# A change to a kernel

A Trainium2 kernel in raw Bass. Each change is traced through the code before it is run; then its result is given, and at the end why.

## The inputs

From the reference program:

~~~python
kernel_name = 'mk_decoder_preln_d2_seqx_r4_5f9f77'
~~~

The reference program's inputs, by name, type and shape:

~~~text
x: float32 [8, 112, 512]
ctx_2048: float32 [8, 375, 512]
mask_BxS2_ik0: int32 [8, 375]
mask_BxS2_bk0: bool [8, 375]
L0_attn_wq: float32 [512, 512]
L0_attn_bq: float32 [512]
L0_attn_wk: float32 [512, 512]
L0_attn_bk: float32 [512]
L0_attn_wv: float32 [512, 512]
L0_attn_bv: float32 [512]
L0_attn_wo: float32 [512, 512]
L0_attn_bo: float32 [512]
L0_xattn_Wq: float32 [512, 512]
L0_xattn_bq: float32 [512]
L0_xattn_Wk: float32 [512, 512]
L0_xattn_bk: float32 [512]
L0_xattn_Wv: float32 [512, 512]
L0_xattn_bv: float32 [512]
L0_xattn_Wo: float32 [512, 512]
L0_xattn_bo: float32 [512]
L0_xattn_ln_gamma: float32 [512]
L0_xattn_ln_beta: float32 [512]
L0_xattn_residual_scale: float32 []
L0_ffn_ln1_w: float32 [512]
L0_ffn_ln2_w: float32 [512]
L0_ffn_Wq: float32 [512, 4096]
L0_ffn_Wk: float32 [512, 512]
L0_ffn_Wv: float32 [512, 512]
L0_ffn_Wo: float32 [4096, 512]
L0_ffn_Wr: float32 [512, 32]
L0_ffn_expert_bias: float32 [32]
L0_ffn_Wg: float32 [32, 512, 256]
L0_ffn_Wu: float32 [32, 512, 256]
L0_ffn_Wd: float32 [32, 256, 512]
L0_ffn_Wsg: float32 [512, 256]
L0_ffn_Wsu: float32 [512, 256]
L0_ffn_Wsd: float32 [256, 512]
L1_attn_Wq: float32 [512, 512]
L1_attn_Wk: float32 [512, 512]
L1_attn_Wv: float32 [512, 512]
L1_attn_Wo: float32 [512, 512]
L1_attn_learnable_bias: float32 [32, 256]
L1_attn_softmax_offset: float32 [32]
L1_xattn_norm_w: float32 [512]
L1_xattn_wq: float32 [512, 512]
L1_xattn_wk: float32 [512, 512]
L1_xattn_wv: float32 [512, 512]
L1_xattn_wo: float32 [512, 512]
L1_xattn_wg: float32 [512, 512]
L1_ffn_w_gate: float32 [2048, 512]
L1_ffn_w_up: float32 [2048, 512]
L1_ffn_w_down: float32 [512, 2048]
~~~

## The kernel

This version passes the check below. Parts that the changes do not touch are left out, as marked.

~~~python
import math
from collections import namedtuple
from contextlib import ExitStack, contextmanager
import numpy as np
import concourse.bass as bass
from concourse import mybir
F32 = mybir.dt.float32
F32R = mybir.dt.float32r
BF16 = mybir.dt.bfloat16
I32 = mybir.dt.int32
U8 = mybir.dt.uint8
ALU = mybir.AluOpType
# ... lines 13 to 15 left out
B, S, D = 8, 112, 512
KC = D // P
T = B * S
NH = 2
HB = B // NH
HT = T // NH
S2 = 375
CK = 3
CW = S2 // CK
S2P = S2 + 1
NEG = -1.0e30
ROPE_BASE = 10000.0
E_MOE, TOPK, EI = 32, 8, 256
NC = EI // P
NP_ = 3
HP = P // 2
NHALF = B * S * TOPK // HP + E_MOE - 1
NBLK = (NHALF + 1) // 2
# ... lines 34 to 40 stand in the diff
SBUF_TOP = 229344
NT = T // P
ROWS_AT = SBUF_TOP - 4 * NT * D
GATE_AT = ROWS_AT - 4 * NT * D
PAIR = 4 * 2 * D
TROWS = (T // P + 1) * P
HR = D + E_MOE
EW = 2 * KC * EI + NC * D
FFN = 2048
NG = 4
GQ = 8
PW = EW // NP_
CONSTS = {}
_at = 0
for _name, _w in (("ident", P), ("halves", 2), ("causal", S),
# ... lines 56 to 79 left out
def ring_parts(b):
    at, left = b * S % RT, S
    while left:
        now = min(left, RT - at)
        yield slice(at, at + now), slice(S - left, S - left + now)
        at, left = (at + now) % RT, left - now
# ... lines 86 to 96 left out
class Early:
# ... lines 98 to 103 left out
    def load(self, sp, loaded):
        for src, raw in zip(self.srcs, self.raws):
            sp.dma_start(raw, src).then_inc(loaded, 16)
    def split_high(self, act, loaded, hi_done):
        act.wait_ge(loaded, 16 * len(self.raws))
        for raw, hi in zip(self.raws, self.his):
            act.activation(hi, raw, ACT.Copy).then_inc(hi_done, 1)
# ... lines 111 to 117 left out
class Norm:
    def __init__(self, nc, g, name, src, kind, eps2=0.0, w=None, keep=None, rows=None, ready=0, loads=(),
# ... lines 120 to 123 left out
        sem = self.stack.enter_context(semaphores(nc, name))
# ... lines 125 to 129 left out
        self.ahead, self.first = (), None
        (self.stats_done, self.aggr_done, self.var_done, self.rstd_done, self.h_done, self.ssq_done, self.ms_done,
         self.rrms_done, self.y_done, self.tr_done, self.hi_done, self.lo_done, self.early_in, self.early_hi,
         self.early_lo) = map(sem, ("stats", "aggr", "var", "rstd", "h", "ssq", "ms", "rrms", "y", "tr", "hi", "lo",
                                    "early_in", "early_hi", "early_lo"))
    def begin(self, ctx, early, ahead=(), first=None):
        ctx.enter_context(self.stack)
        self.early, self.ahead, self.first = early, ahead, first
# ... lines 138 to 176 left out
    def lead_high(self, act, b, bank):
        act.wait_ge(self.tr_done, b + 1)
        act.activation(self.lead_parts[0][:, :, tile(b)], bank[:, :].rearrange("p (k s) -> p k s", k=KC),
                       ACT.Copy).then_inc(self.hi_done, 1)
# ... lines 181 to 184 left out
    def sync(self, sp):
# ... lines 186 to 190 left out
        for dst, src, arrived in self.ahead:
# ... lines 192 to 241 left out
    def scalar(self, act):
        g = self.g
        def transposed_high(b):
            act.wait_ge(self.tr_done, b + 1)
            act.activation(g.hT_hi[:, :, tile(b)], g.bank[b][:, :].rearrange("p (k s) -> p k s", k=KC),
                           ACT.Copy).then_inc(self.hi_done, 1)
        if self.arrived:
            pieces = len(self.early.raws)
            act.wait_ge(self.arrived, 16 * pieces)
            for b in range(NT):
                if b < pieces:
                    act.activation(self.early.his[b], self.early.raws[b], ACT.Copy).then_inc(self.early_hi, 1)
# ... lines 254 to 274 left out
def project(nc, g, norm, name, w_dram, M, out, weights, bias=None, scale=None, rope=None, value=None, also=None,
            early=None, meanwhile=None, parts=None, spill=None, needs=None,
            halve=None, attend=None):
    with ExitStack() as ctx:
        def sb(n, shape, dt=F32):
            return ctx.enter_context(nc.sbuf_tensor(f"{name}_{n}", shape, dt))
        sem = ctx.enter_context(semaphores(nc, name))
        raw, w_hi, w_lo = weights
        if also:
            also_dram, also_raw, also_all_hi, also_all_lo, also_arrived = also
            AW = also_all_hi.shape[1] // (M // 2)
            also_in, also_hi, also_lo, also_seen = map(sem, ("also_in", "also_hi", "also_lo", "also_seen"))
        if early:
            early_in, early_hi, early_lo = map(sem, ("early_in", "early_hi", "early_lo"))
        raw_in = [sem("raw_in0"), sem("raw_in1")]
        hi_done, lo_done, mm_done, out_done = map(sem, ("hi", "lo", "mm", "out"))
        top = ROWS_AT if name == "f_k" else ROWS_AT - PAIR
        if rope:
# ... lines 293 to 295 left out
            swap_done, sin_done, cos_done = map(sem, ("swap", "sin", "cos"))
        if value:
# ... lines 298 to 300 left out
            v_in, v_set, v_hi_done, v_lo_done, v_mm, v_done, part_done = map(
                sem, ("v_in", "v_set", "v_hi", "v_lo", "v_mm", "v_done", "part"))
        assert nc.sbuf_base <= top, (name, nc.sbuf_base, top)
# ... lines 304 to 319 left out
        def _(sp):
# ... lines 321 to 330 left out
            def more_also(i):
                if also and not also_arrived:
                    sp.wait_ge(also_lo, i)
                    sp.dma_start(also_raw[:, :], also_dram[:, bass.ds(i * AW, AW)]).then_inc(also_in, 16)
# ... lines 335 to 346 left out
        def _(act):
            def split_high(i, u):
                act.wait_ge(raw_in[u], 16 * i)
                act.activation(w_hi[:, u, :], raw[:, u, :], ACT.Copy).then_inc(hi_done, 1)
            def also_part(i):
                return also_raw[:, bass.ds(i * AW, AW)] if also_arrived else also_raw[:, :]
            def body(i, last):
                if value and last and not attend:
                    act.wait_ge(v_in, 16)
                    act.activation(v_hi[:, :, :], v_raw[:, :, :], ACT.Copy).then_inc(v_hi_done, 1)
                for u in range(2):
# ... lines 358 to 360 left out
                    for t in range(NH if rope and not near else 0):
# ... lines 362 to 364 left out
                        act.activation(turned[0:64, r, :], g.bank[r][64:P, 0:HT], ACT.Copy).then_inc(swap_done, 1)
                        act.activation(turned[64:P, r, :], g.bank[r][0:64, 0:HT], ACT.Copy).then_inc(swap_done, 1)
                for k in value_chunks(i):
                    act.wait_ge(v_in, 16)
                    act.activation(v_hi[:, k, :], v_raw[:, k, :], ACT.Copy).then_inc(v_hi_done, 1)
                if also:
# ... lines 371 to 374 left out
                    act.activation(also_all_hi[:, bass.ds(i * AW, AW)], also_part(i), ACT.Copy).then_inc(also_hi, 1)
# ... lines 376 to 383 left out
            if parts:
                act.wait_ge(spill[2], 16)
                for b in range(B):
                    act.wait_ge(v_mm, b + 1)
                    act.activation(parts[0](b), g.bank[4 + b % 4][0:S, :], ACT.Copy).then_inc(part_done, 1)
            if halve:
                q_half, scales = halve
                act.wait_ge(out_done, 4 + KC * NH)
                for h in range(2):
                    act.activation(q_half[:, h], out[:, 0:KC, 0:S], ACT.Copy, scale=scales[:, h:h + 1]
# ... lines 394 to 399 left out
        def _(pool):
# ... lines 401 to 412 left out
            def body(i, last):
# ... lines 414 to 427 left out
                if also:
                    pool.wait_ge(also_hi, i + 1)
                    pool.sem_inc(also_seen, 1)
                    raw_part = also_raw[:, bass.ds(i * AW, AW)] if also_arrived else also_raw[:, :]
                    pool.tensor_tensor(also_all_lo[:, bass.ds(i * AW, AW)], raw_part,
                                       also_all_hi[:, bass.ds(i * AW, AW)].bitcast(F32), ALU.subtract).then_inc(also_lo, 1)
# ... lines 434 to 483 left out
        def _(pe):
# ... lines 485 to 508 left out
            if value and not attend:
                pe.wait_ge(v_lo_done, 1)
                rows, count = (P, NT) if heads is None else (S, B)
                for b in range(count):
                    if b >= 4:
                        pe.wait_ge(v_done, b - 3)
                    now = slice(b * rows, (b + 1) * rows)
                    for k in range(KC):
                        x = mm3(pe, g.bank[4 + b % 4][0:rows, :], g.hT_hi[:, k, now],
                                g.hT_lo[:, k, now], v_hi[:, k, :], v_lo[:, k, :], k == 0, k == KC - 1)
# ... lines 519 to 523 left out
def self_attention(nc, g, block, sem, v_lo_done, out_done, all_out, halves_done, name, low, x, qT, kT, v, v_parts, heads, scale,
# ... lines 525 to 551 left out
    (wo_in, q_done, s_done, sr_done, top_done, sub_done, exp_done, t_done, pT_done, pv_done, few_done, rT_mm,
     r_done, oT_done, y_done, add_done, bo_done, sink_set) = map(sem, (
# ... lines 554 to 557 left out
    assert at[0] <= ROWS_AT - PAIR, (name, at[0])
# ... lines 559 to 601 left out
    def _(act):
        def take_q(b):
            if b >= 2:
                act.wait_ge(s_done, SG * (b - 1))
            for i in range(2):
                act.activation(q_half[b % 2][:, i], qT[:, :, b * S:(b + 1) * S], ACT.Copy,
# ... lines 608 to 611 left out
        def turned(n, j):
# ... lines 613 to 615 left out
            act.activation(pT[:, j], ps_t[j % 2][0:NK, 0:4 * S].rearrange("p (h s) -> p h s", h=4), ACT.Copy
                           ).then_inc(pT_done, 1)
        def inverses(b):
# ... lines 619 to 621 left out
            act.activation(r_T[:, :, :], ps_y[:, 0:KC * S].rearrange("p (c s) -> p c s", c=KC), ACT.Copy
# ... lines 623 to 720 left out
    def _(pe):
        def scores(n):
            b = n // SG
            now = slice(b * S, (b + 1) * S)
# ... lines 725 to 732 left out
            for r, (c, i) in enumerate(rounds(n)):
                for j in range(4):
                    q = qT[head_rows(j), c, now] if SG == 1 else q_half[b % 2][head_rows(j), i, c, :]
                    s = pe.matmul(ps_s[j][0:S, r * S:(r + 1) * S], q, kT[head_rows(j), c, now], start=True, stop=True)
# ... lines 737 to 778 left out
        def project_v(b):
            now = slice(b * S, (b + 1) * S)
            for k in range(KC):
                y = mm3(pe, v_bank(b)[0:S, :], g.hT_hi[:, k, now], g.hT_lo[:, k, now], v_parts[0][:, k, :],
# ... lines 783 to 816 left out
def cross_attention(nc, g, name, x, qT, ctx_dram, context, w_hi, w_lo, wo_dram, kind, k_bias=None, v_bias=None,
# ... lines 818 to 821 left out
    with ExitStack() as ctx:
        def sb(n, shape, dt=F32):
            return ctx.enter_context(nc.sbuf_tensor(f"{name}_{n}", shape, dt))
        sem = ctx.enter_context(semaphores(nc, name))
# ... lines 826 to 834 left out
        (wo_in, c_in, c_hi_done, c_lo_done, kv_mm, kv_done, s_done, exp_done, pv_done, r_done, oT_done, y_done, rows_done,
         add_done) = map(sem, (
             "wo_in", "c_in", "c_hi", "c_lo", "kv_mm", "kv", "s", "exp", "pv", "r", "oT", "y", "rows", "add"))
        if clip:
            s_clip = sb("s_clip", [CW, 4, CK, S])
            p_sum = sb("p_sum", [CW, 2, 4, S])
            part_sum, p_sum_done, ones_done = map(sem, ("part_sum", "p_sum", "ones"))
# ... lines 842 to 846 left out
            clip_done, beta_done, st_done, mv_done, var_done, rstd_done, sc_done = map(
                sem, ("clip", "beta", "st", "mv", "var", "rstd", "sc"))
        else:
# ... lines 850 to 855 left out
            one_set, top_done, t_done, pT_done, rd_done, wide_done, rT_mm = map(
                sem, ("one", "top", "t", "pT", "rd", "wide", "rT_mm"))
        ps_s, ps_kv, ps_o, ps_y = g.bank[0:4], g.bank[4:6], g.bank[6], g.bank[7]
        assert nc.sbuf_base <= (ROWS_AT if clip else GATE_AT - 4 * EW), (name, nc.sbuf_base, ROWS_AT if clip else GATE_AT - 4 * EW)
# ... lines 860 to 918 left out
        def _(act):
            def split_high(b):
# ... lines 921 to 923 left out
                act.activation(c_hi[b % 2][:, :, :], c_raw[:, :, :], ACT.Copy).then_inc(c_hi_done, 1)
# ... lines 925 to 1289 left out
def group_attention(nc, g, name, x2, q, kT, v_parts, weights, wq_dram, wo_dram, rope, causal, refill):
# ... lines 1291 to 1297 left out
    with ExitStack() as ctx:
        def sb(n, shape, dt=F32):
            return ctx.enter_context(nc.sbuf_tensor(f"{name}_{n}", shape, dt))
        sem = ctx.enter_context(semaphores(nc, name))
# ... lines 1302 to 1316 left out
        (wh_done, wl_done, qm_done, swap_done, sin_done, cos_done, q_done) = map(sem, (
            "wh", "wl", "qm", "swap", "sin", "cos", "q"))
        (wo_in, wo_free, woh_done, wol_done) = map(sem, ("wo_in", "wo_free", "woh", "wol"))
        (s_done, sr_done, top_done, sub_done, exp_done, den_done, r_done, pn_done, t_done, ph_done, pT_done, pv_done, oh_done, ol_done,
         y_done, add_done) = map(sem, (
# ... lines 1322 to 1433 left out
        def _(act):
            def split_high(i):
# ... lines 1436 to 1439 left out
                act.activation(w_hi[:, i % 2, :], raw[:, i % 2, :], ACT.Copy).then_inc(wh_done, 1)
            def swap(i):
# ... lines 1442 to 1446 left out
                act.activation(turned[0:64, i % 2, :], ps_q[i % 2][64:P, 0:HT], ACT.Copy).then_inc(swap_done, 1)
                act.activation(turned[64:P, i % 2, :], ps_q[i % 2][0:64, 0:HT], ACT.Copy).then_inc(swap_done, 1)
            def output_weights(grp, half):
                for p in (2 * half, 2 * half + 1):
# ... lines 1451 to 1455 left out
                    act.activation(wo_hi[:, piece(p)], wo_raw[:, piece(p % 2)], ACT.Copy).then_inc(woh_done, 1)
# ... lines 1457 to 1459 left out
            def turned_rows(n, u):
# ... lines 1461 to 1463 left out
                act.activation(pT_hi[:, u], heads(score_bank(n, u)[0:S]), ACT.Copy).then_inc(ph_done, 1)
            def heads_high(n, u):
# ... lines 1466 to 1469 left out
                for k, to, at in parts_of(b):
                    o = act.activation(oT_hi[:, (NT * grp + k) % 2, 4 * u:4 * u + 4, to], heads(ps_o[u])[:, :, at], ACT.Copy)
# ... lines 1472 to 1494 left out
        def _(dve):
# ... lines 1496 to 1504 left out
            def put_q(i):
# ... lines 1506 to 1508 left out
                now = q[:, m, t * HT:(t + 1) * HT]
                dve.wait_ge(sin_done, i + 1)
                dve.wait_ge(cos_done, i + 1)
                dve.tensor_tensor(now, now, turned[:, i % 2, :], ALU.add).then_inc(q_done, 1)
# ... lines 1513 to 1587 left out
        def _(pe):
            def query(i):
# ... lines 1590 to 1595 left out
                for k in range(KC):
                    at = slice(k * P, (k + 1) * P)
                    now = slice(t * HT, (t + 1) * HT)
                    o = mm3(pe, ps_q[i % 2][:, 0:HT], w_hi[:, i % 2, at], w_lo[:, i % 2, at],
                            g.hT_hi[:, k, now], g.hT_lo[:, k, now], k == 0, k == KC - 1)
                o.then_inc(qm_done, 1)
            def scores(n):
                grp, b = divmod(n, B)
                now = slice(b * S, (b + 1) * S)
                pe.wait_ge(q_done, UG * grp + (GQ if b < HB else UG))
                for u in range(2):
# ... lines 1607 to 1610 left out
                    for j in range(4):
                        s = pe.matmul(score_bank(n, u)[0:S, j * S:(j + 1) * S], q[:, 4 * u + j, now], kT[:, grp, now],
# ... lines 1613 to 1649 left out
            for n in range(N):
# ... lines 1651 to 1662 left out
                for now in tiles_now:
                    out_rows(*now)
# ... lines 1665 to 1671 left out
def moe(nc, g, name, x, x_back, x2, w, wr_dram, bias, consts_dram, w_dram, rows_dram, sums_dram):
    with ExitStack() as ctx:
        def sb(n, shape, dt=F32):
            return ctx.enter_context(nc.sbuf_tensor(f"{name}_{n}", shape, dt))
        sem = ctx.enter_context(semaphores(nc, name))
# ... lines 1677 to 1688 left out
        assert NMCONST + KC * E_MOE + NT * TOPK >= HR
        assert 4 * (T + 5 * NT * E_MOE + 32) >= 4 * (2 * KC * P + 2 * D)
        bT = nc.alloc_sbuf_tensor_at(f"{name}_bT", [P, 2, KC, P], F32, offset=front_at)
        yb = nc.alloc_sbuf_tensor_at(f"{name}_yb", [P, 2, D], F32, offset=front_at + 4 * 2 * KC * P)
        y = sb("y", [P, NT, D])
        hT = sb("hT", [P, KC, T])
        shared = sb("shared", [P, EW])
        ring = sb("ring", [P, (RING + 1) * EW])
# ... lines 1697 to 1702 left out
        before = sb("before", [P, P], BF16)
# ... lines 1704 to 1711 left out
        row = sb("row", [P, NT, TOPK])
        ended = sb("ended", [E_MOE, 1])
        past = sb("past", [E_MOE, NHC], BF16)
        etab = sb("etab", [1, NHC], I32)
        used = sb("used", [E_MOE, 1])
        used16 = sb("used16", [E_MOE, 2], BF16)
        rank = sb("rank", [E_MOE, 1])
        ranked = sb("ranked", [E_MOE, E_MOE], BF16)
        id16 = sb("id16", [E_MOE, 2], BF16)
        ended16 = sb("ended16", [E_MOE, 2], BF16)
        rtab = sb("rtab", [1, NHC], I32)
        order = sb("order", [1, E_MOE], I32)
        ends = sb("ends", [1, E_MOE], I32)
        to_slot = sb("to_slot", [1, E_MOE])
        slots_at = sb("slots_at", [1, E_MOE], I32)
# ... lines 1727 to 1732 stand in the diff
        idx = sb("idx", [P, NBC], I32)
        upper_idx = sb("upper_idx", [HP, NBC], I32)
        rows = [sb(f"slot_rows{i}", [P, HR]) for i in range(NR - 1)]
        rows.append(nc.alloc_sbuf_tensor_at(f"{name}_slot_rows{NR - 1}", [P, HR], F32, offset=after_scores))
        zero = rows[2][:, :]
        silu = sb("silu", [P, 2, EI])
        prod = sb("prod", [P, 2, EI])
        aT = sb("aT", [P, 2, NC, P])
        ps_n, ps_r = g.bank[0:4], g.bank[4:6]
        ps_gu, ps_a, ps_d, ps_t = g.bank[0:2], g.bank[2], g.bank[3:5], g.bank[5:7]
        ps_c, ps_l = g.bank[5], g.bank[7]
        ps_pos = ps_c[:, 0:NT * E_MOE].rearrange("p (b e) -> p b e", b=NT)
        ps_cnt = ps_c[0:E_MOE, 256:258]
        ps_start = ps_c[:, 260:260 + 2 * E_MOE]
        ps_end = ps_c[0:E_MOE, 328:330]
# ... lines 1748 to 1754 left out
        def mconst(n):
            return mc[:, MCONSTS[n][0]:MCONSTS[n][0] + MCONSTS[n][1]]
        LOADS = (NT + 1) // 2
        (consts_in, wr_in, shared_in, ring_in, rows_set, tail_set, share_set, sums_set) = map(sem, (
            "consts_in", "wr_in", "shared_in", "ring_in", "rows_set", "tail_set", "share_set", "sums_set"))
        early_in = [sem(f"early_in{h}") for h in range(LOADS)]
        late_in = [sem(f"late_in{h}") for h in range(LOADS)]
        rows_in = [sem(f"rows_in{i}") for i in range(NR)]
        summed = [sem(f"summed{i}") for i in range(4)]
        odd_in, odd_first, odd_done = map(sem, ("odd_in", "odd_first", "odd"))
        (zero_set, c16_done, aggr_done, sq_done, ms_done, rrms_done, y_done, tr_done, hT_done, x_done) = map(sem, (
            "zero", "c16", "aggr", "sq", "ms", "rrms", "y", "tr", "hT", "x"))
        (sc_done, scT_done, sct_done, sig_done, step, pos_done, nb_step, start_done, key_step, etab_done,
         or_done, list_done, idx_done) = map(sem, (
             "sc", "scT", "sct", "sig", "step", "pos", "nb_step", "start", "key_step", "etab", "or",
# ... lines 1770 to 1776 stand in the diff
        STEP_MASK = 2 * NT + 2
        STEP_SHARE = 2 * NT + 6
        def sums_of(n):
            return n % 2 if n < NBLK - TAIL else 0
        def pairs_in(at, n):
            return sum(sums_of(m) == at for m in range(n))
        def load_even(e, i, into, arrived):
            e.wait_ge(summed[i], 16 * pairs_in(0, NBLK))
            for h in range(LOADS):
                to = min(2 * h + 2, NT)
                e.dma_start(into[:, 2 * h:to, :],
                            sums_dram[i][2 * h * P:to * P, :].rearrange("(b s) d -> s b d", s=P)
                            ).then_inc(arrived[h], 16)
        def unit_of(b):
            return b if b < FRONT else NBLK + b
        def added_by(u):
            return min(u + 1, FRONT) + max(u - FRONT - NBLK + 1, 0)
        @block.sync
        def _(sp):
# ... lines 1796 to 1809 left out
            for r in range(E_MOE):
                if r >= RING:
                    last = sp.value_load(ends[0:1, r - RING:r - RING + 1], min_val=0, max_val=NBLK)
                expert = sp.value_load(order[0:1, r:r + 1], min_val=0, max_val=E_MOE - 1)
                at = sp.value_load(slots_at[0:1, r:r + 1], min_val=0, max_val=RING * EW)
                if r:
                    sp.wait_ge(ring_in, 16 * r)
                if r >= RING:
                    sp.wait_ge(dn_done, last + FRONT)
                sp.dma_start(ring[:, bass.ds(at, EW)], w_dram[bass.ds(expert, 1)].squeeze(0)).then_inc(ring_in, 16)
            sp.wait_ge(ring_in, 16 * E_MOE)
# ... lines 1821 to 1823 left out
        def _(pool):
            def gather(n):
                if n >= NR:
                    pool.wait_ge(prod_done, FRONT + n - NR + 1)
                    pool.wait_ge(bt_done, n - NR + 1)
                pool.indirect_dma_start(rows[n % NR][:, :], None, rows_dram[:, :],
                                        bass.IndirectOffsetOnAxis(ap=idx[:, n:n + 1], axis=0)
                                        ).then_inc(rows_in[n % NR], 16)
            def scatter(n):
                pool.wait_ge(yb_done, n + 1)
                at = sums_of(n)
                for i, places in ((2 * at, idx[0:HP, n:n + 1]), (2 * at + 1, upper_idx[:, n:n + 1])):
                    if pairs_in(at, n):
                        pool.wait_ge(summed[i], 16 * pairs_in(at, n))
                    pool.indirect_dma_start(sums_dram[i][:, :], bass.IndirectOffsetOnAxis(ap=places, axis=0),
                                            yb[halves[i % 2], n % 2, :], None, compute_op=ALU.add).then_inc(summed[i], 16)
            pool.memset(zero, 0.0).then_inc(zero_set, 1)
            pool.wait_ge(ms_done, 1)
            pool.tensor_tensor(rrms[:, :], ms[:, :], g.const("power"), ALU.pow).then_inc(rrms_done, 1)
            pool.wait_ge(y_done, NT)
            pool.wait_ge(x_back, 16)
            for b in range(NT):
                pool.tensor_tensor(x[:, b, :], x[:, b, :], x2[:, b, :], ALU.add).then_inc(x_done, 1)
            pool.wait_ge(idx_done, 3)
            pool.wait_ge(rows_set, 16 * NT)
# ... lines 1849 to 1861 stand in the diff
            def silu_of(u):
                act.wait_ge(gu_done, u + 1)
                act.activation(silu[:, u % 2, :], ps_gu[u % 2][:, 0:EI], ACT.Silu).then_inc(silu_done, 1)
            def collect_a(u):
                act.wait_ge(at_done, u + 1)
                if u >= 2:
                    act.wait_ge(dn_done, u - 1)
                act.activation(aT[:, u % 2, :, :], ps_a[:, u % 2 * EI:(u % 2 + 1) * EI].rearrange("p (c s) -> p c s", c=NC),
                               ACT.Copy).then_inc(aT_done, 1)
            def collect_rows(n):
                act.wait_ge(bt_done, n + 1)
                if n >= 2:
                    act.wait_ge(gu_done, FRONT + n - 1)
                act.activation(bT[:, n % 2], ps_t[n % 2][:, :].rearrange("p (k s) -> p k s", k=KC),
                               ACT.Copy).then_inc(bT_done, 1)
            for b in range(NT):
                act.wait_ge(tr_done, b + 1)
                act.activation(hT[:, :, tile(b)], ps_n[b % 4][:, :].rearrange("p (k s) -> p k s", k=KC), ACT.Copy).then_inc(hT_done, 1)
            for t in range(NH):
                act.wait_ge(sc_done, t + 1)
                act.activation(scT[:, t * HT:(t + 1) * HT], ps_r[t][0:E_MOE, 0:HT], ACT.Copy).then_inc(scT_done, 1)
# ... lines 1883 to 1885 left out
            def weigh_blocks(b):
                act.wait_ge(ob_done, b + 1)
                act.activation(one_blk[:, b % 4], one_blk[:, b % 4].bitcast(F32), ACT.Copy,
                               scale=mconst("token")[:, b:b + 1]).then_inc(or_done, 1)
            silu_of(0)
            silu_of(1)
            collect_a(0)
            silu_of(2)
            collect_a(1)
            silu_of(3)
            collect_a(2)
            weigh_blocks(0)
            weigh_blocks(1)
            silu_of(4)
            for b in range(2, NT):
                weigh_blocks(b)
            def upper_slot(n):
                rank = act.value_load(rtab[0:1, 2 * n + 1:2 * n + 2], min_val=0, max_val=E_MOE - 1)
# ... lines 1904 to 1920 stand in the diff
                    act.wait_ge(summed[i], 16 * pairs_in(1, NBLK))
                    act.dma_start(into[:, :, :], sums_dram[i][0:T, :].rearrange("(b s) d -> s b d", b=NT)).then_inc(odd_in, 16)
# ... lines 1923 to 1946 stand in the diff
            collect_a(unit_of(FRONT))
            silu_of(unit_of(FRONT + 1))
            act.wait_ge(odd_done, NT)
            load_even(act, 1, x2, late_in)
            collect_a(unit_of(FRONT + 1))
        @block.vector
        def _(dve):
            def prod_shared(b):
                u = unit_of(b)
                dve.wait_ge(silu_done, u + 1)
                if u >= 2:
                    dve.wait_ge(at_done, u - 1)
                dve.tensor_tensor(prod[:, u % 2, :], ps_gu[u % 2][:, EI:2 * EI], silu[:, u % 2, :],
                                  ALU.mult).then_inc(prod_done, 1)
            def add_shared(b):
                u = unit_of(b)
                dve.wait_ge(dn_done, u + 1)
                dve.wait_ge(x_done, b + 1)
                if b >= FRONT:
# ... lines 1966 to 2006 left out
            def places():
# ... lines 2008 to 2037 left out
                dve.tensor_scalar(to_slot[:, :], ps_used[0:1, :], float(EW), None, ALU.mult).then_inc(tab_step, 1)
# ... lines 2039 to 2044 left out
                dve.tensor_scalar(slots_at[:, :], to_slot[:, :], float(RING * EW), None, ALU.add).then_inc(tabs_done, 1)
# ... lines 2046 to 2068 left out
            dve.tensor_copy(before[:, :], mconst("before")).then_inc(c16_done, 1)
# ... lines 2070 to 2088 left out
            add_shared(4)
            def prod_block(n):
                u = FRONT + n
                expert = [dve.value_load(etab[0:1, 2 * n + i:2 * n + i + 1], min_val=0, max_val=E_MOE - 1) for i in range(2)]
                dve.wait_ge(silu_done, u + 1)
                dve.wait_ge(at_done, u - 1)
                for i, now in enumerate(halves):
                    p = dve.scalar_tensor_tensor(prod[now, u % 2, :], ps_gu[u % 2][now, EI:2 * EI],
                                                 rows[n % NR][now, bass.ds(expert[i] + D, 1)], silu[now, u % 2, :],
                                                 ALU.mult, ALU.mult)
                p.then_inc(prod_done, 1)
            def collect_y(n):
                dve.wait_ge(dn_done, FRONT + n + 1)
                if n >= 2:
                    at = sums_of(n - 2)
                    dve.wait_ge(summed[2 * at], 16 * pairs_in(at, n - 1))
                    dve.wait_ge(summed[2 * at + 1], 16 * pairs_in(at, n - 1))
                dve.tensor_copy(yb[:, n % 2, :], ps_d[(FRONT + n) % 2][:, :]).then_inc(yb_done, 1)
            def collect_block(n):
                u = FRONT + n
                dve.wait_ge(at_done, u + 1)
                dve.wait_ge(dn_done, u - 1)
                dve.tensor_copy(aT[:, u % 2], ps_a[:, u % 2 * EI:(u % 2 + 1) * EI].rearrange("p (c s) -> p c s", c=NC)
                                ).then_inc(aT_done, 1)
            def add_odd(b):
                dve.wait_ge(odd_in, 32)
                dve.wait_ge(x_done, NT)
                if b < FRONT:
                    dve.wait_ge(add_done, b + 1)
# ... lines 2118 to 2130 stand in the diff
                dve.wait_ge(early_in[b // 2], 16)
                dve.tensor_tensor(x[:, b, :], x[:, b, :], y[:, b, :], ALU.add).then_inc(first_sum, 1)
            def add_last(b):
                dve.wait_ge(late_in[b // 2], 16)
                dve.wait_ge(first_sum, b + 1)
# ... lines 2136 to 2141 stand in the diff
            add_shared(5)
            for b in range(6):
                add_first(b)
            add_shared(6)
            add_first(6)
            for b in range(NT):
                add_last(b)
        @block.tensor
        def _(pe):
            def gate_up(u, b):
                if u >= 2:
                    pe.wait_ge(prod_done, u - 1)
                for k in range(KC):
                    at = 2 * EI * k
                    o = pe.matmul(ps_gu[u % 2][:, :], hT[:, k, tile(b)], shared[:, at:at + D],
                                  start=(k == 0), stop=(k == KC - 1))
                o.then_inc(gu_done, 1)
# ... lines 2159 to 2165 stand in the diff
                              start=(k == 0), stop=(k == KC - 1))
                    o = pe.matmul(ps_gu[u % 2][HP:P, :], bT[:, n % 2, k, HP:P], upper[:, n % 2, at:at + D],
                                  start=(k == 0), stop=(k == KC - 1))
                o.then_inc(gu_done, 1)
            def turn_a(u):
                pe.wait_ge(prod_done, u + 1)
                if u >= 2:
                    pe.wait_ge(aT_done, u - 1)
                for c in range(NC):
                    t = pe.transpose(ps_a[:, u % 2 * EI + c * P:u % 2 * EI + (c + 1) * P], prod[:, u % 2, tile(c)],
                                     g.const("ident"))
                t.then_inc(at_done, 1)
            def down_waits(u):
                pe.wait_ge(aT_done, u + 1)
                if u >= 2:
                    pe.wait_ge(add_done, added_by(u - 2))
                if u >= FRONT + 2:
                    pe.wait_ge(yb_done, min(u - FRONT - 1, NBLK))
# ... lines 2184 to 2190 stand in the diff
                              start=(c == 0), stop=(c == NC - 1))
                    o = pe.matmul(ps_d[u % 2][HP:P, :], aT[:, u % 2, c, HP:P], upper[:, n % 2, at:at + D],
                                  start=(c == 0), stop=(c == NC - 1))
                o.then_inc(dn_done, 1)
            def shared_up(b):
                gate_up(unit_of(b), b)
            def shared_down(b):
                u = unit_of(b)
                turn_a(u)
                down_waits(u)
                for c in range(NC):
                    at = 2 * KC * EI + c * D
                    o = pe.matmul(ps_d[u % 2][:, :], aT[:, u % 2, c, :], shared[:, at:at + D],
                                  start=(c == 0), stop=(c == NC - 1))
                o.then_inc(dn_done, 1)
# ... lines 2206 to 2259 left out
            shared_up(3)
            shared_down(2)
            lists(0)
            lists(1)
            shared_up(4)
            for b in range(2, NT):
                lists(b)
            shared_down(3)
            shared_down(4)
            def turn_rows(n):
                pe.wait_ge(rows_in[n % NR], 16 * (n // NR + 1))
                if n >= 2:
                    pe.wait_ge(bT_done, n - 1)
                for k in range(KC):
                    t = pe.transpose(ps_t[n % 2][:, k * P:(k + 1) * P], rows[n % NR][:, k * P:(k + 1) * P], g.const("ident"))
# ... lines 2275 to 2300 stand in the diff
                shared_down(b)
def experts(nc, g, norm, name, w_dram, E, x, a_hi, weights, out):
    U = NH * NC
    early_tiles, late_tiles = range(0, HT // P), range(HT // P, NT)
    with ExitStack() as ctx:
        def sb(n, shape, dt=F32):
            return ctx.enter_context(nc.sbuf_tensor(f"{name}_{n}", shape, dt))
        sem = ctx.enter_context(semaphores(nc, name))
        raw, w_hi, w_lo = weights
        silu = sb("silu", [P, NC, HT])
        prod = sb("prod", [P, NC, HT])
        a_lo = sb("a_lo", [P, 2, NC, T], F32R)
        ps_g, ps_u, ps_d = g.bank[0:2], g.bank[2:4], g.bank[4:8]
        (raw_in, hi_done, lo_done, gu_done, silu_done, prod_done, ah_done, al_done, d_done, acc_done,
         stored) = map(sem, ("raw_in", "hi", "lo", "gu", "silu", "prod", "ah", "al", "d", "acc", "stored"))
        block = ctx.enter_context(nc.Block())
        assert nc.sbuf_base <= GATE_AT - 4 * EW
        PR0, AC0, D0 = NC, NT, NT
# ... lines 2319 to 2333 left out
        def _(sp):
            def body(e, slot, first, last):
                if not first:
                    sp.wait_ge(norm.early_lo, NP_)
                    sp.wait_ge(lo_done, NP_ * e)
                    sp.dma_start(raw[:, :], w_dram[bass.ds(e, 1)].squeeze(0)).then_inc(raw_in, 16)
# ... lines 2340 to 2360 left out
        def _(act):
            def split_high(e, slot, i):
                if i == 0:
                    act.wait_ge(raw_in, 16 * e)
                act.activation(w_hi[:, slot, i * PW:(i + 1) * PW], raw[:, i * PW:(i + 1) * PW], ACT.Copy).then_inc(hi_done, 1)
            def body(e, slot, first, last):
                for n in range(U):
                    t, c = divmod(n, NC)
# ... lines 2369 to 2371 left out
                    act.activation(a_hi[:, slot, c, half(t)], prod[:, c, :], ACT.Copy).then_inc(ah_done, 1)
# ... lines 2373 to 2380 left out
        def _(dve):
# ... lines 2382 to 2385 left out
            def unit(e, slot, n):
                t, c = divmod(n, NC)
# ... lines 2388 to 2409 left out
        def _(pe):
            def gate_up(e, slot, n):
                t, c = divmod(n, NC)
                pe.wait_ge(prod_done, U * e + n + 1)
                for ps, base in ((ps_g, 0), (ps_u, KC * EI)):
                    for k in range(KC):
                        at = slice(base + k * EI + c * P, base + k * EI + (c + 1) * P)
# ... lines 2417 to 2425 left out
            def down(e, slot, tiles):
                for k in tiles:
                    pe.wait_ge(acc_done, bank_free(e, k))
                    for c in range(NC):
                        at = slice(2 * KC * EI + c * D, 2 * KC * EI + (c + 1) * D)
                        y = mm3(pe, ps_d[k % 4][:, :], a_hi[:, slot, c, tile(k)], a_lo[:, slot, c, tile(k)],
                                w_hi[:, slot, at], w_lo[:, slot, at], c == 0, c == NC - 1)
                    y.then_inc(d_done, 1)
            def body(e, slot, first, last):
# ... lines 2435 to 2451 left out
                pe.wait_ge(al_done, U * e + NC)
# ... lines 2453 to 2478 left out
def program(nc, a, out):
    with ExitStack() as ctx:
# ... lines 2481 to 2483 left out
        g.bank = [ctx.enter_context(nc.psum_tensor(f"bank{i}", [P, 512], F32)) for i in range(8)]
# ... lines 2485 to 2507 left out
        loaded = nc.alloc_semaphore("loaded")
# ... lines 2509 to 2511 left out
        x_kv_in, x_ctx_in, y_kv_in, y_ctx_in, b_bias_in, y_mask_in = (
            nc.alloc_semaphore(n) for n in ("x_kv_in", "x_ctx_in", "y_kv_in", "y_ctx_in", "b_bias_in", "y_mask_in"))
# ... lines 2514 to 2525 left out
        small_loads = [(pvec[:, :], a["pvec"], pvec_in), (x_mask[:, :], a["x_mask"], loaded), (y_mask[:, :], a["y_mask"], loaded),
                       (rows0[:, :], a["rows"][0:NROW0].partition_broadcast(P), loaded),
                       (rows[:, :], a["rows"][NROW0:NROW].partition_broadcast(P), loaded)]
        def small_parts(dve):
            dve.memset(g.ones[:, :], 1.0).then_inc(ready, 1)
            dve.wait_ge(loaded, 16 * 4)
# ... lines 2532 to 2545 left out
        def expert_weights(st, name, raw):
            return (raw,
                    st.enter_context(nc.sbuf_tensor(f"{name}_w_hi", [P, 2, EW], F32R)),
                    st.enter_context(nc.sbuf_tensor(f"{name}_w_lo", [P, 2, EW], F32R)))
# ... lines 2550 to 2593 left out
        with ExitStack() as st:
# ... lines 2595 to 2598 left out
            assert (nc.sbuf_base + 31) // 32 * 32 == f_raw_at
# ... lines 2600 to 2616 left out
        with ExitStack() as st:
            qk = st.enter_context(nc.sbuf_tensor("b_qk", [P, 2 * KC, T], F32))
            v = st.enter_context(nc.sbuf_tensor("b_v", [S, 2, 2 * D], F32))
            bias = st.enter_context(nc.sbuf_tensor("b_bias", [S, 32, S], F32))
# ... lines 2621 to 2624 left out
            with transposed(nc, g, "b"), value_parts(nc, "b") as v_parts, ExitStack() as w:
# ... lines 2626 to 2631 left out
                norm = Norm(nc, g, "b_norm", x, "ln", rows=norm_rows).begin(
                    w, first_pair(a["b_wqk"], weights),
                          ahead=[(bias[:, :, :], a["b_bias"], b_bias_in),
# ... lines 2635 to 2644 left out
        with ExitStack() as st:
# ... lines 2646 to 2658 left out
            z_raw = nc.alloc_sbuf_tensor_at("z_raw", [P, EW], F32, offset=GATE_AT - 4 * EW)
# ... lines 2660 to 2664 left out
        with ExitStack() as st:
            a_hi = st.enter_context(nc.sbuf_tensor("z_a_hi", [P, 2, NC, T], F32R))
            assert (nc.sbuf_base + 31) // 32 * 32 == z_hT_at
            with transposed(nc, g, "z", z_norm.lead_parts), ExitStack() as w:
                weights = expert_weights(w, "z", z_raw)
                z_norm.begin(w, first_expert(a["z_w"], weights))
                experts(nc, g, z_norm, "z_exp", a["z_w"], FFN // EI, x, a_hi, weights, out)
# ... lines 2672 to 2676 left out
def expert_rows(gate, up, down):
    e = gate.shape[0]
    gu = [w.reshape(e, KC, P, EI).transpose(0, 2, 1, 3).reshape(e, P, KC * EI) for w in (gate, up)]
    return np.concatenate(gu + [down.reshape(e, NC, P, D).transpose(0, 2, 1, 3).reshape(e, P, NC * D)], axis=2)
def routed_rows(gate, up, down):
    e = gate.shape[0]
    gu = np.stack([w.reshape(e, KC, P, EI) for w in (gate, up)], axis=3)
    gu = gu.transpose(0, 2, 1, 3, 4).reshape(e, P, 2 * KC * EI)
    return np.concatenate([gu, down.reshape(e, NC, P, D).transpose(0, 2, 1, 3).reshape(e, P, NC * D)], axis=2)
def packed(i):
# ... lines 2687 to 2747 left out
    o["z_w"] = expert_rows(*(i["L1_ffn_" + n].reshape(FFN // EI, EI, D).transpose(0, 2, 1) for n in ("w_gate", "w_up")),
                           i["L1_ffn_w_down"].T.reshape(FFN // EI, EI, D))
# ... lines 2750 to 2778 left out
~~~

## The check

Each version is built for the chip and then run in the instruction-level simulator with its race detector on. The run must end, and the outputs must be finite and agree with the reference within bounds. A version can fail by a data race, a semaphore race, a deadlock, NaN or inf, wrong values, a read of memory that it has not written, or a refusal by the build. The simulator fills memory that was never written with NaN and refuses most reads of bytes that still belong to an earlier tile.

## Change 1, to the kernel above

~~~diff
--- before.py
+++ after.py
@@ -34,7 +34,7 @@
 NBC = NBLK + NBLK % 2
 NHC = 2 * NBC
 RT = 3 * P
-NR = 4
+NR = 6
 TAIL = 10
 RING = 5
 FRONT = 5
@@ -1727,6 +1727,7 @@
         upper_at = (nc.sbuf_base + 31) // 32 * 32
         one_row = sb("one_row", [P, 4, TOPK, P], F32R)
         one_blk = sb("one_blk", [P, 4, TOPK, NBC], F32R)
+        assert NBLK % 2 == 0
         assert 4 * TOPK * (P + NBC) >= 2 * EW
         upper = nc.alloc_sbuf_tensor_at(f"{name}_upper", [P, 2, EW], F32, offset=upper_at)
         spare = sb("spare", [P, NBC])
@@ -1770,7 +1771,7 @@
              "list", "idx"))
         (gu_done, silu_done, prod_done, at_done, aT_done, dn_done, add_done) = map(sem, (
             "gu", "silu", "prod", "at", "aT", "dn", "add"))
-        (bt_done, bT_done, yb_done, upper_done) = map(sem, ("bt", "bT", "yb", "upper"))
+        (bt_done, bT_done, yb_done, upper_gate, upper_down) = map(sem, ("bt", "bT", "yb", "upper_gate", "upper_down"))
         (tab_step, rank_mm, tab_mm, tabs_done, ob_done, row_done, first_sum, total_sum) = map(sem, (
             "tab_step", "rank_mm", "tab_mm", "tabs", "ob", "row", "first_sum", "total_sum"))
         block = ctx.enter_context(nc.Block())
@@ -1849,13 +1850,16 @@
             pool.wait_ge(tail_set, 16)
             pool.wait_ge(share_set, 16)
             pool.wait_ge(sums_set, 64)
-            for n in range(3):
+            for n in range(4):
                 gather(n)
-            for n in range(NBLK):
-                if n + 3 < NBLK:
-                    gather(n + 3)
+            for n in range(0, NBLK, 2):
+                for ahead in (n + 4, n + 5):
+                    if ahead < NBLK:
+                        gather(ahead)
                 if n:
+                    scatter(n - 2)
                     scatter(n - 1)
+            scatter(NBLK - 2)
             scatter(NBLK - 1)
         @block.scalar
         def _(act):
@@ -1904,17 +1908,17 @@
                 slot = act.snap(rank % RING * EW)
                 act.wait_ge(ring_in, rank * 16 + 16)
                 return slot
-            def copy_upper_gate(n, slot):
+            def copy_upper_gate(n):
                 if n >= 2:
                     act.wait_ge(gu_done, FRONT + n - 1)
                 for i in range(2):
-                    act.activation(upper[:, n % 2, i * KC * EI:(i + 1) * KC * EI], ring[:, bass.ds(slot + i * KC * EI, KC * EI)],
-                                   ACT.Copy).then_inc(upper_done, 1)
-            def copy_upper_down(n, slot):
+                    act.activation(upper[:, n % 2, i * KC * EI:(i + 1) * KC * EI],
+                                   ring[:, bass.ds(slots[n] + i * KC * EI, KC * EI)], ACT.Copy).then_inc(upper_gate, 1)
+            def copy_upper_down(n):
                 if n >= 2:
                     act.wait_ge(dn_done, FRONT + n - 1)
-                act.activation(upper[:, n % 2, 2 * KC * EI:EW], ring[:, bass.ds(slot + 2 * KC * EI, NC * D)],
-                               ACT.Copy).then_inc(upper_done, 1)
+                act.activation(upper[:, n % 2, 2 * KC * EI:EW], ring[:, bass.ds(slots[n] + 2 * KC * EI, NC * D)],
+                               ACT.Copy).then_inc(upper_down, 1)
             def load_odd():
                 act.wait_ge(x_done, NT)
                 for i, into in ((2, y), (3, x2)):
@@ -1923,24 +1927,22 @@
             collect_a(3)
             act.wait_ge(tabs_done, 4)
             act.wait_ge(list_done, NT)
-            slot = upper_slot(0)
-            copy_upper_gate(0, slot)
+            slots = {0: upper_slot(0)}
+            copy_upper_gate(0)
             collect_a(4)
-            copy_upper_down(0, slot)
-            slot = upper_slot(1)
-            copy_upper_gate(1, slot)
+            slots[1] = upper_slot(1)
+            copy_upper_gate(1)
             collect_rows(0)
             collect_rows(1)
-            copy_upper_down(1, slot)
-            for n in range(NBLK):
-                if 1 <= n < NBLK - 1:
-                    slot = upper_slot(n + 1)
-                    copy_upper_gate(n + 1, slot)
-                silu_of(FRONT + n)
-                if 1 <= n < NBLK - 1:
-                    copy_upper_down(n + 1, slot)
-                if n + 2 < NBLK:
-                    collect_rows(n + 2)
+            for n in range(0, NBLK, 2):
+                for now in (n, n + 1):
+                    silu_of(FRONT + now)
+                    if now + 2 < NBLK:
+                        slots[now + 2] = upper_slot(now + 2)
+                        copy_upper_gate(now + 2)
+                        collect_rows(now + 2)
+                copy_upper_down(n)
+                copy_upper_down(n + 1)
                 if n == NBLK - TAIL + 2:
                     load_odd()
             silu_of(unit_of(FRONT))
@@ -2118,13 +2120,16 @@
                 dve.tensor_tensor(x[:, b, :], x[:, b, :], y[:, b, :], ALU.add).then_inc(odd_first, 1)
                 dve.wait_ge(odd_first, b + 1)
                 dve.tensor_tensor(x[:, b, :], x[:, b, :], x2[:, b, :], ALU.add).then_inc(odd_done, 1)
-            for n in range(NBLK):
+            for n in range(0, NBLK, 2):
                 prod_block(n)
+                prod_block(n + 1)
                 if n:
+                    collect_y(n - 2)
                     collect_y(n - 1)
                 collect_block(n)
-                if n >= NBLK - 3:
-                    for b in range(3 * (n - NBLK + 3), min(3 * (n - NBLK + 3) + 3, NT)):
+                collect_block(n + 1)
+                if n >= NBLK - 4:
+                    for b in range(3) if n == NBLK - 4 else range(3, NT):
                         add_odd(b)
             def add_first(b):
                 dve.wait_ge(add_done, b + 1)
@@ -2136,6 +2141,7 @@
                 dve.tensor_tensor(x[:, b, :], x[:, b, :], x2[:, b, :], ALU.add).then_inc(total_sum, 1)
                 dve.wait_ge(total_sum, b + 1)
                 dve.bn_stats(g.stats[:, b, :], x[:, b, :])
+            collect_y(NBLK - 2)
             collect_y(NBLK - 1)
             prod_shared(5)
             prod_shared(6)
@@ -2159,7 +2165,7 @@
             def gate_up_halves(n, slot):
                 u = FRONT + n
                 pe.wait_ge(prod_done, u - 1)
-                pe.wait_ge(upper_done, 3 * n + 2)
+                pe.wait_ge(upper_gate, 2 * n + 2)
                 for k in range(KC):
                     at = 2 * EI * k
                     pe.matmul(ps_gu[u % 2][0:HP, :], bT[:, n % 2, k, 0:HP], ring[:, bass.ds(slot + at, D)],
@@ -2184,7 +2190,7 @@
             def down_halves(n, slot):
                 u = FRONT + n
                 down_waits(u)
-                pe.wait_ge(upper_done, 3 * n + 3)
+                pe.wait_ge(upper_down, n + 1)
                 for c in range(NC):
                     at = 2 * KC * EI + c * D
                     pe.matmul(ps_d[u % 2][0:HP, :], aT[:, u % 2, c, 0:HP], ring[:, bass.ds(slot + at, D)],
@@ -2275,26 +2281,31 @@
                 t.then_inc(bt_done, 1)
             pe.wait_ge(tabs_done, 4)
             pe.wait_ge(etab_done, 1)
-            turn_rows(0)
-            turn_rows(1)
+            for n in range(4):
+                turn_rows(n)
             def slot_of(n):
                 rank = pe.value_load(rtab[0:1, 2 * n:2 * n + 1], min_val=0, max_val=E_MOE - 1)
                 return pe.snap(rank % RING * EW), pe.snap(rank * 16 + 16)
-            slot, loaded = slot_of(0)
-            for n in range(NBLK):
-                pe.wait_ge(ring_in, loaded)
-                pe.wait_ge(bT_done, n + 1)
-                gate_up_halves(n, slot)
-                if n + 1 < NBLK:
-                    slot_next, loaded = slot_of(n + 1)
+            slots = {0: slot_of(0), 1: slot_of(1)}
+            for n in range(0, NBLK, 2):
+                for now in (n, n + 1):
+                    slot, loaded = slots[now]
+                    pe.wait_ge(ring_in, loaded)
+                    pe.wait_ge(bT_done, now + 1)
+                    gate_up_halves(now, slot)
+                    if now + 2 < NBLK:
+                        slots[now + 2] = slot_of(now + 2)
                 if n:
-                    down_halves(n - 1, slot_before)
-                if n + 2 < NBLK:
-                    turn_rows(n + 2)
+                    down_halves(n - 2, slots[n - 2][0])
+                    down_halves(n - 1, slots[n - 1][0])
+                for ahead in (n + 4, n + 5):
+                    if ahead < NBLK:
+                        turn_rows(ahead)
                 turn_a(FRONT + n)
-                slot_before, slot = slot, slot_next
-            down_halves(NBLK - 1, slot_before)
+                turn_a(FRONT + n + 1)
             shared_up(FRONT)
+            down_halves(NBLK - 2, slots[NBLK - 2][0])
+            down_halves(NBLK - 1, slots[NBLK - 1][0])
             for b in range(FRONT, NT):
                 if b + 1 < NT:
                     shared_up(b + 1)
~~~

### Trace

1. Hunks in order.
 - `NR` 4→6: the `rows` tiles, `rows_in` semaphores and the slot `n % NR`.
 - An assert that `NBLK` is even.
 - `upper_done` splits into `upper_gate` and `upper_down`.
 - Pool: four gathers up front, then pairs of gathers and scatters.
 - ACT: `slots` dictionary, `copy_upper_gate` two blocks ahead, `copy_upper_down` in pairs at the end of a trip.
 - DVE: `prod_block`, `collect_y` and `collect_block` in pairs, with `add_odd` split 3 and 4; one more `collect_y` at the tail.
 - PE: waits on the two new semaphores, four `turn_rows` up front, `gate_up_halves`, `down_halves`, `turn_rows` and `turn_a` in pairs, and `shared_up(FRONT)` moved ahead of the last two downs.

2. Constants. T = 896, NT = 7, HP = 64. NHALF = 7168/64 + 31 = 143, so NBLK = 72 and the assert holds. HR = 544, so two more row tiles take 4352 bytes per partition. The total cannot be formed because allocation lines are left out. `rows[2]` remains an ordinary tile for `zero`. The tile at `after_scores` moves from block 3 to block 5, and both are gathered after the same `idx_done` wait.

3. Can a gather overwrite a live row tile? `gather(6)` waits `prod_done` ≥ 5+6-6+1 = 6, which is block 0's product after five shared ones, and `bt_done` ≥ 1. Both readers of slot 0 are then finished. `turn_rows(6)` waits `rows_in[0]` ≥ 32, matching the second gather. This closes.

4. Do the four leading `turn_rows` hang? `turn_rows(2)` waits `bT_done` ≥ 1 and `turn_rows(3)` waits ≥ 2. ACT issues `collect_rows(0)` and `collect_rows(1)` before its loop, needing only `bt_done` 1 and 2. `turn_rows(4)` in trip 0 needs `bT_done` 3; `collect_rows(2)` needs `gu_done` ≥ 6, already issued by PE. No cycle here. Each of the two `ps_t` banks is rewritten only after its collection.

5. New upper counts. `copy_upper_gate` makes two increments per block, so `2 * n + 2` fits block n; `copy_upper_down` makes one, so `n + 1` fits. Overwriting: the gate copy of n waits `gu_done` ≥ 5+n-1, the end of `gate_up_halves(n-2)`; the down copy waits `dn_done` ≥ 5+n-1, the end of `down_halves(n-2)`. In trip n ACT's `copy_upper_down(n + 1)` needs down n-1, which PE issues in that same trip from material finished earlier. Closed.

6. Weight ring. `upper_slot(now+2)` waits for its rank to load, and SP waits `dn_done` for the expert five ranks back. At trip n the second request is half 2n+7, while only downs through n-1 can be issued before PE wants more. This would hang only if the old expert ended at half 2n or later, that is, if four consecutive experts held six halves or fewer between them. The mean load is 224 tokens, close to four halves each. It is a data-dependent risk whose router values are not printed; it does not decide alone.

7. Double buffers on DVE and PE. `down_halves(n-2)` waits `yb_done` ≥ n-3 and `down_halves(n-1)` waits ≥ n-2; both come from DVE's previous trip. `collect_y(n-1)` waits for the scatters of n-3, issued by Pool in its previous trip. `collect_block(n+1)` waits `dn_done` ≥ 5+n, which is down n-1, placed before `turn_a` in trip n. These agree at n = 2, 36 and 70.

8. Now `ps_a`. It is `g.bank[2]`, a single bank, and block u uses columns `u % 2 * EI` onward: 256 fp32 columns, 1 KiB of the 2 KiB bank. So both halves share a bank across all quadrants. Question: can PE write one half while DVE reads the other?
 In the old code the trip was `down_halves(n - 1)`, then `turn_a(FRONT + n)`. `down_waits` contains `pe.wait_ge(aT_done, u + 1)`, so the read of block n-1 out of bank 2 ended before the next transpose began.

9. In the new code `turn_a(FRONT + n)` is followed directly by `turn_a(FRONT + n + 1)`. Take n = 0. `turn_a(5)` waits `prod_done` ≥ 6 and `aT_done` ≥ 4, writes columns 256-511 of bank 2, and raises `at_done` to 6. `turn_a(6)` waits `prod_done` ≥ 7 and `aT_done` ≥ 5, then writes columns 0-255. `aT_done` ≥ 5 is the shared unit 4, not block 0.
 DVE runs `prod_block(0)`, `prod_block(1)`, then `collect_block(0)`: `at_done` ≥ 6, `dn_done` ≥ 4, and a `tensor_copy` from `ps_a` columns 256-511. Does anything put this read before `turn_a(6)`? `prod_done` 7 is raised before it, not after. Does anything put it after `turn_a(6)`? It needs `at_done` 6, not 7. Nothing orders them.

10. Do disjoint columns excuse it? The Trainium skill's PSUM page states that a TensorE write and a VectorE access to one bank and quadrant collide even at disjoint columns, and that software must order them. Both accesses cover 128 partitions. At n = 36 the units are 41 and 42, and the same gap recurs; likewise at n = 70. The removed wait was the one inside `down_halves`, which used to stand between two transposes.

11. Remaining places. `ps_gu` alternates banks 0 and 1; `gate_up_halves(n+1)` writes the other bank from the one ACT and DVE read, and a bank's next write waits for its product. `ps_d` likewise uses two banks, guarded by `yb_done`. `load_odd` at n = 64 is even, so it is reached; it needs scatters through block 61, issued in Pool's trip 62. `add_odd` at n = 68 and 70 covers b = 0-2 and 3-6. At the tail `shared_up(5)` is unit 77 and waits `prod_done` ≥ 76, block 70, which suffices for its bank.

12. Weighing: the ring hang needs unusually small neighbouring experts. The unordered access to bank 2 is present from the first pair on every schedule, with transpose and copy becoming ready at nearly the same moment. The forecast is a PSUM bank conflict between `turn_a(FRONT + n + 1)` and `collect_block(n)`, reported as a data race.

Verdict before the run: it fails with a data race (chance of passing: 9 in 100).

### Result

The version failed with a data race.

~~~text
PsumBankConflict: PSUM bank conflict (core 0): DVE READ(bank2) and the earlier PE WRITE(bank2) both use PSUM bank 2, partitions 0-31, and nothing orders them: the earlier instruction is PE instruction #5177 and engine DVE is only synchronized with PE instructions through #5175.
Prior Instruction I-21104 :  PE Matmult out=[dt.float32@bank2_set+128:[[512, 128], [1, 128]]] in=[dt.float32@consts_set:[[697, 128], [1, 128]], dt.float32@m_prod_set+128:[[512, 128], [1, 128]]] start_tensor_calc=True stop_tensor_calc=True is_transpose=True tile_size=(128, 128) tile_position=(0, 0)  update:S[m_at]++1
Current Instruction I-17730 : DVE TensorCopy wait:S[m_dn]>=4 out=[dt.float32@m_aT_set+256:[[512, 128], [1, 256]]] in=[dt.float32@bank2_set+256:[[512, 128], [1, 256]]]  update:S[m_aT]++1
~~~

## Trying a fix

Steps 8 to 10 found this fault. The message's PE transpose into bank 2 at +128 is the second half of `turn_a(6)`, unit 6; the DVE copy from +256 is `collect_block(0)`, unit 5. The copy needs `at_done` for both transposes of its pair before reading.

~~~diff
--- before.py
+++ after.py
@@ -2109,5 +2109,5 @@
             def collect_block(n):
                 u = FRONT + n
-                dve.wait_ge(at_done, u + 1)
+                dve.wait_ge(at_done, u + 2 - n % 2)
                 dve.wait_ge(dn_done, u - 1)
                 dve.tensor_copy(aT[:, u % 2], ps_a[:, u % 2 * EI:(u % 2 + 1) * EI].rearrange("p (c s) -> p c s", c=NC)
~~~

An even block now waits for `turn_a(FRONT + n + 1)`, so both writes to bank 2 precede both copies. The next pair's transposes follow downs that wait for both `aT_done` counts. No new cycle appears: the second transpose needs only the product issued earlier on DVE and the copy of block n-1. Remaining risks are the ring lookahead of step 6, which depends on unprinted router values, and a fault hidden behind this one. Chance of passing: 82 in 100.

The patched version passed the check.

The run confirms that raising the `at_done` count of even blocks removes the race and leaves the build, the values and the run's end intact; it was not run on a chip. This is a cure. It gives up the overlap of an even block's copy with the next transpose, which one bank forbids anyway. The forecast's "the copy of block n-1" is inexact for n = 0: there `aT_done` ≥ 5 counts shared unit 4, collected by ACT.

## Why change 1 failed

The rule is the Trainium skill's PSUM page's: software must order two engines' accesses by bank and quadrant, not by address, so the column half that `u % 2 * EI` picks does not keep the transpose of one block apart from the copy of the other.

Before the change, `down_halves(n - 1)`, whose `down_waits` needs `aT_done` ≥ `u + 1`, stood between the transposes of successive blocks. On a chip an overlapping TensorE write and VectorE read raises `PSUM_COLLISION` and mostly returns wrong data, so a chip would be exposed (not run).

The trace in hindsight. Step 9 decided it, with step 10 supplying the bank rule.

Step 10 is false in "The removed wait was the one inside `down_halves`": that wait is still in `down_waits`. From n = 2 on two `down_halves` calls precede both transposes, and at n = 0 `if n:` skips them, so none stands between the transposes.

Step 12's "ready at nearly the same moment" was a guess; no timing is printed.

Step 6's ring hang was left open on unprinted router values. The patched version keeps that ring code and ended, so the hang does not occur with these inputs; others are not run.

Step 2 formed no space total because allocation lines are left out. The patched version keeps `NR = 6` and built, so space holds.

To carry over. When a change issues two TensorE writes back to back into column halves of one PSUM bank on the same quadrants, and another engine reads the first half, check that the read is ordered after the second write, or the second write after the read; disjoint columns do not separate them.
